# A change to a kernel

A Trainium2 kernel in raw Bass. Each change is traced through the code before it is run; then its result is given, and at the end why.

## The inputs

From the reference program:

~~~python
kernel_name = 'mk_gnn_preln_d4_gnn_r32_1f10a5'
~~~

The reference program's inputs, by name, type and shape:

~~~text
x: float32 [3125, 32]
src: int32 [53125]
dst: int32 [53125]
edge_attr_16: float32 [53125, 16]
edge_type_20: int32 [53125]
L0_gnn_V1: float32 [8, 32, 32]
L0_gnn_a1: float32 [20, 8]
L0_gnn_loop1: float32 [32, 32]
L0_gnn_b1: float32 [32]
L0_gnn_V2: float32 [8, 32, 32]
L0_gnn_a2: float32 [20, 8]
L0_gnn_loop2: float32 [32, 32]
L0_gnn_b2: float32 [32]
L2_gnn_W1f: float32 [80, 64]
L2_gnn_b1f: float32 [64]
L2_gnn_W2f: float32 [64, 32]
L2_gnn_b2f: float32 [32]
L2_gnn_W1b: float32 [80, 64]
L2_gnn_b1b: float32 [64]
L2_gnn_W2b: float32 [64, 32]
L2_gnn_b2b: float32 [32]
L2_gnn_W1n: float32 [64, 64]
L2_gnn_b1n: float32 [64]
L2_gnn_W2n: float32 [64, 32]
L2_gnn_b2n: float32 [32]
L3_gnn_Wq: float32 [32, 32]
L3_gnn_Wk: float32 [32, 32]
L3_gnn_Wv: float32 [32, 32]
L3_gnn_Wo: float32 [32, 32]
~~~

## The kernel

This version passes the check below. Parts that the changes do not touch are left out, as marked.

~~~python
from contextlib import ExitStack
import concourse.bass as bass
from concourse import mybir
ALU = mybir.AluOpType
ACT = mybir.ActivationFunctionType
F32 = mybir.dt.float32
BF16 = mybir.dt.bfloat16
F16 = mybir.dt.float16
I32 = mybir.dt.int32
U32 = mybir.dt.uint32
AX_X = mybir.AxisListType.X
P = 128
N = 3125
E = 53125
R = 20
# ... lines 16 to 19 left out
HEADS, DH = 4, 8
# ... lines 21 to 24 left out
EP = P
EC = (E + P - 1) // P
FULL = EC - 1
REST = E - P * FULL
G = 8
BUFS = 5
T = ((E - NB) // P + NB + BUFS * G - 1) // (BUFS * G) * (BUFS * G)
ROUNDS = T // G // BUFS
ONE, DSTL, SRC, TYPE, REC = FE, FE + 1, FE + 2, FE + 3, FE + 4
SB = 4
QJ = (NB // 4) * P + LAST
# ... lines 36 to 41 stand in the diff
    def done(self, instruction):
        instruction.then_inc(self.sem, 1)
        self.count += 1
        self.eng.wait_ge(self.sem, self.base + self.count)
# ... lines 46 to 52 left out
    def stage(function, i, k, behind, *more):
        i, k = i + (k - behind) // BUFS, (k - behind) % BUFS
        if not isinstance(i, int) or 0 <= i < rounds:
            function(i, i * BUFS + k, k, *more)
    return stage
def load_aligned(eng, unused, regs, table, first):
    before = first % 4
    eng.load(unused[0:before] + regs, table[:, first - before:first + len(regs)])
def top(x):
    v = x.bitcast(BF16)
    dims = " ".join(f"d{i}" for i in range(1, len(x.shape) - 1))
    v = v.rearrange(f"p {dims} (x two) -> p {dims} x two", two=2)
    return v[(slice(None),) * (len(x.shape)) + (1,)]
def split_parts(dve, v, x):
    v.done(dve.tensor_tensor(x[:, 1], x[:, 0], top(x[:, 0]), ALU.subtract))
    return dve.tensor_tensor(x[:, 2], x[:, 1], top(x[:, 1]), ALU.subtract)
def build(nc, a, out):
    ctx = ExitStack()
    def sb(stack, name, shape, dt=F32):
        return stack.enter_context(nc.sbuf_tensor(name, shape, dt))
    def ps(stack, name, shape, dt=F32):
        return stack.enter_context(nc.psum_tensor(name, shape, dt))
    taken = []
    def sem(stack, name):
        taken.append(stack.enter_context(nc.semaphore(name)))
        return taken[-1]
    def clear_semaphores():
        with nc.Block() as block:
            @block.gpsimd
            def _(pool):
                numbers = sorted(x.num for x in taken)
                first = numbers[0]
                for n, following in zip(numbers, numbers[1:] + [None]):
                    if following != n + 1:
                        pool.sem_clear(range(first, n + 1))
                        first = following
        taken.clear()
    with ctx:
# ... lines 91 to 98 left out
        s = {
            "ident": sb(ctx, "ident", [P, P]),
            "identb": sb(ctx, "identb", [P, P], BF16),
            "iota": sb(ctx, "iota", [P, P]),
            "iotab": sb(ctx, "iota_bf16", [P, P], BF16),
# ... lines 104 to 110 left out
            "dstl": sb(ctx, "dst_in_block", [P, T]),
            "dcol": sb(ctx, "dst_columns", [1, 2, T], I32),
            "last_tile": sb(ctx, "last_tiles", [1, NB], I32),
            "any_tile": sb(ctx, "any_tiles", [1, NB]),
            "idx_src": sb(ctx, "src_indices", [P, T], U32),
            "node": sb(ctx, "node_numbers", [P, NB]),
            "lane": sb(ctx, "lane_number", [P, 1]),
            "begin": sb(ctx, "block_begins", [P, T]),
# ... lines 119 to 124 stand in the diff
        with ExitStack() as with_records:
            s["rec"] = sb(with_records, "records", [P, T, REC])
            with ExitStack() as first:
                s["idx_msg"] = sb(first, "message_indices", [P, T], U32)
                s["w_term"] = sb(first, "w_rel_term", [F, R, F])
                second = relation_weights(a, s, sb, sem, first, 2)
# ... lines 131 to 137 left out
        clear_semaphores()
        attention_layer(nc, a, s, d, out, sb, ps, sem)
def nodes_in(sp, tile, dram, signal):
# ... lines 141 to 151 stand in the diff
        records_staged = sem(st, "records_staged")
        W, load_weights, make_weights, w_ready = relation_weights(a, s, sb, sem, st, 1)
        with ExitStack() as st2:
            mask = sb(st2, "block_mask", [EP, NB, EC])
            rank = sb(st2, "rank", [EP, NB, EC])
# ... lines 157 to 183 left out
            with nc.Block() as block:
                @block.sync
                def _(sp):
# ... lines 187 to 189 left out
                    sp.dma_start(dst[:, 0:FULL], a["dst"][whole].rearrange("(p c) -> p c", p=P)).then_inc(loaded, 16)
# ... lines 191 to 208 left out
                def _(pool):
# ... lines 210 to 222 left out
                    for m in (s["ident"], s["identb"]):
                        pool.affine_select(out=m[:], in_=m[:], compare_op=ALU.not_equal, fill=1.0, base=0,
                                           pattern=[[-1, P]], channel_multiplier=1).then_inc(consts, 1)
                    pool.affine_select(out=below[:], in_=below[:], compare_op=ALU.is_ge, fill=1.0, base=0,
                                       pattern=[[-1, P]], channel_multiplier=1).then_inc(consts, 1)
# ... lines 228 to 301 left out
                def _(pe):
# ... lines 303 to 305 left out
                    pe.matmul(pcnt[:, NB:2 * NB], below[0:EP, :], cnt[:], start=False, stop=True,
                              skip_group_check=True).then_inc(counts_ready, 1)
# ... lines 308 to 312 left out
                        .then_inc(tmap, 1)
        with ExitStack() as st2:
# ... lines 315 to 320 stand in the diff
                    pool.wait_ge(records_staged, 2)
                    for c in range(EC):
                        pool.indirect_dma_start(
                            out=d["sorted"], out_offset=bass.IndirectOffsetOnAxis(ap=row[:, c:c + 1], axis=0),
                            in_=stage[:, c, :], in_offset=None).then_inc(sent[c % SB], 16)
                    for g in range(SB):
                        pool.wait_ge(sent[g], 16 * len(range(g, EC, SB)))
# ... lines 328 to 331 left out
                def _(dve):
                    make_weights(dve)
# ... lines 334 to 339 stand in the diff
                    tiles["pe"](pe)
                @block.sync
                def _(sp):
                    front["sp"](sp)
def block_limits(s, sb, ps, sem, st):
# ... lines 345 to 347 left out
    vs, ready, rep = (sem(st, f"limits_{n}") for n in ("steps", "ready", "replicated"))
    def dve_part(dve):
        v = Steps(dve, vs)
        v.done(dve.tensor_copy(dblk[:], s["dcol"][:, 1, :]))
        v.done(dve.memset(edge[:], NEG))
        v.done(dve.tensor_tensor(edge[:, 1:T], dblk[:, 1:T], dblk[:, 0:T - 1], ALU.not_equal))
        v.done(dve.tensor_scalar(edge[:, 1:T], edge[:, 1:T], NEG, None, ALU.mult))
        dve.tensor_copy(edge[:, T:2 * T - 1], edge[:, 1:T]).then_inc(ready, 1)
        dve.wait_ge(rep, 1)
        v.done(dve.tensor_copy(s["begin"][:], po[0][:, 0:T]))
        dve.tensor_copy(s["end"][:], po[1][:, 0:T])
        dve.tensor_scalar(s["keep"][:], s["begin"][:], 0.0, None, ALU.is_equal)
        dve.tensor_copy(s["anyt"][:], po[0][:, T:T + NB])
    def pe_part(pe):
        pe.wait_ge(ready, 1)
        pe.matmul(po[0][:, 0:T], s["ones"][0:1, :], edge[:, 0:T], start=True, stop=True)
        pe.matmul(po[0][:, T:T + NB], s["ones"][0:1, :], s["any_tile"][:], start=False, stop=True,
                  skip_group_check=True)
# ... lines 366 to 370 left out
def edge_indices(s, d, sb, sem, st):
    f = sb(st, "index_scratch", [P, T])
    back = [sem(st, f"records_back{c}") for c in range(PARTS)]
    vs, ready = (sem(st, f"index_{n}") for n in ("steps", "ready"))
# ... lines 375 to 380 left out
    def dve_part(dve):
        v = Steps(dve, vs)
        for c in range(PARTS):
            sl = slice(c * PT_, (c + 1) * PT_)
            dve.wait_ge(back[c], 16)
            v.done(dve.tensor_scalar(f[:, sl], s["rec"][:, sl, SRC], float(R), None, ALU.mult))
            dve.tensor_tensor(s["idx_msg"][:, sl], f[:, sl], s["rec"][:, sl, TYPE], ALU.add).then_inc(ready, 1)
        v.done(dve.tensor_copy(s["dstl"][:], s["rec"][:, :, DSTL]))
        v.done(dve.tensor_copy(s["idx_src"][:], s["rec"][:, :, SRC]))
# ... lines 390 to 405 left out
    v.done(dve.scalar_tensor_tensor(out=h3, in0=c3, scalar=0.0, in1=bc(3), op0=ALU.max, op1=ALU.mult))
# ... lines 407 to 447 left out
def table_stage(nc, a, s, d, sb, ps, sem, st, layer, W, w_ready):
# ... lines 449 to 451 left out
    py = [[ps(st, f"p_message{layer}{i}{j}", [P, BANK]) for j in range(2)] for i in range(2)]
    x_in, x_zeroed = (sem(st, f"{n}{layer}") for n in ("x_in", "x_zeroed"))
    h_ready, vs, ln_var, ln_std = (sem(st, f"{n}{layer}") for n in ("h_ready", "vsteps", "ln_var", "ln_std"))
    turned, taken, made = (sem(st, f"{n}{layer}") for n in ("turned", "taken", "messages_made"))
# ... lines 456 to 468 left out
    def dve_part(dve, beside=lambda b: None):
        v = Steps(dve, vs)
        if layer == 1:
            dve.memset(s["x"][:], 0.0).then_inc(x_zeroed, 1)
            v.done(dve.memset(s["hT"][F:F + 1, :], 1.0))
            dve.wait_ge(x_in, 32)
            norm_vector(dve, s, v, ln_var, ln_std)
        dve.sem_inc(h_ready, 1)
        copy_transposed(dve, dve.tensor_copy, s, pt, turned, taken)
        for b in range(NB):
            dve.wait_ge(made, b + 1)
            if b >= 2:
                dve.wait_ge(out[b % 2], 16 * (b // 2))
            dve.tensor_copy(y[b % 2][:, 0:half], py[b % 2][0][:, 0:half]).then_inc(got[0], 1)
            beside(b)
# ... lines 484 to 506 left out
RG, RPT, RBUFS = 11, 3, 6
RGT = RG - RPT
RGROUPS = T // RG
assert RGROUPS * RG == T
RW = RPT * P
MIDDLE = NP_ // 2
CHUNKS = (T + P - 1) // P
FIFTHS = 5
def edge_rows(s, d, sb, sem, st, pt):
    srcf = sb(st, "source_centred", [P, T])
    typf = sb(st, "type_float", [P, T])
    turned = [sb(st, f"{n}_turned", [P, CHUNKS, P], F16) for n in ("src", "type")]
    ready, done, copied, out = (sem(st, f"edge_rows_{n}") for n in ("ready", "done", "copied", "out"))
    def dve_part(dve):
        dve.tensor_scalar(srcf[:], s["rec"][:, :, SRC], float(-MIDDLE), None, ALU.add).then_inc(ready, 1)
        dve.tensor_copy(typf[:], s["rec"][:, :, TYPE]).then_inc(ready, 1)
        for i in range(2):
            dve.wait_ge(done, i + 1)
            for c in range(CHUNKS):
                m = min(P, T - c * P)
                last = dve.tensor_copy(turned[i][0:m, c, :], pt[0:m, i * BANK + c * P:i * BANK + (c + 1) * P])
            last.then_inc(copied, 1)
# ... lines 529 to 545 left out
def add_up_pass(nc, a, s, d, sb, ps, sem, k, init, finish):
    name = f"rel{k}"
    with ExitStack() as st:
        acc = ps(st, f"{name}_acc", [P, 2 * BANK])
        parts = init(st, acc)
        with ExitStack() as st1:
            rows = [sb(st1, f"{name}_rows{b}", [P, RGT, F]) for b in range(RBUFS)]
            hot = [sb(st1, f"{name}_onehot{b}", [P, RG, P]) for b in range(RBUFS)]
# ... lines 554 to 621 left out
                    v.done(dve.tensor_copy(lanes[:], s["iota"][:]))
# ... lines 623 to 637 left out
                    def onehots(g, lo, hi):
                        b = g % RBUFS
                        if g >= RBUFS and lo == 0:
                            dve.wait_ge(used, g - RBUFS + 1)
                        last = dve.tensor_tensor(hot[b][:, lo:hi, :], lanes[:].unsqueeze(1).to_broadcast([P, hi - lo, P]),
                                                 s["dstl"][:, g * RG + lo:g * RG + hi].unsqueeze(2)
                                                 .to_broadcast([P, hi - lo, P]), ALU.is_equal)
                        if hi == RG:
                            last.then_inc(hot_ready, 1)
# ... lines 647 to 661 left out
                        dve.tensor_scalar(kinds[g % 2][:], typs[g % RBUFS][:], s["lane"][0:R, 0:1], None, ALU.is_equal)\
# ... lines 663 to 804 left out
        vs, ln_var, ln_std, h_ready, h_out = (sem(st, f"{n}_{tag}") for n in
                                              ("res_steps", "ln_var", "ln_std", "h_ready", "h_out"))
# ... lines 807 to 822 left out
def sum_layer(nc, a, s, d, sb, ps, sem, more):
    G, PT, bufs = 11, 4, 4
    rounds = T // G // bufs
    assert rounds * bufs * G == T
    GT = G - PT
# ... lines 828 to 832 left out
        zeroed, vs = (sem(st, f"sum_{n}") for n in ("zeroed", "steps"))
# ... lines 834 to 877 left out
                    v.done(dve.tensor_copy(lanes[:], s["iota"][:]))
# ... lines 879 to 883 left out
                    def onehots(out, first, n):
                        return dve.tensor_tensor(out, lanes[:].unsqueeze(1).to_broadcast([P, n, P]),
                                                 s["dstl"][:, first:first + n].unsqueeze(2).to_broadcast([P, n, P]),
                                                 ALU.is_equal)
# ... lines 888 to 994 left out
    w_in, w_zero, steps, const = (sem(st, f"flow_{n}") for n in ("weights_in", "w2_zeroed", "front_steps", "iota_made"))
# ... lines 996 to 1015 left out
    def dve_part(dve):
        v = Steps(dve, steps)
        dve.memset(f["W2"][:], 0.0).then_inc(w_zero, 1)
        v.done(dve.memset(f["zeros"][:], 0.0))
        v.done(dve.memset(f["total"][:], 0.0))
        v.done(dve.tensor_copy(si[:], s["rec"][:, :, SRC]))
        v.done(dve.tensor_scalar(si2[:], si[:], 9, 7, ALU.arith_shift_right, ALU.logical_shift_left))
        v.done(dve.tensor_copy(sf[:], si2[:]))
        v.done(dve.tensor_scalar(si2[:], si[:], P - 1, None, ALU.bitwise_and))
        v.done(dve.tensor_copy(f["srcj"][:], si2[:]))
        v.done(dve.tensor_tensor(f["srcj"][:], f["srcj"][:], sf[:], ALU.add))
        v.done(dve.tensor_scalar(si2[:], si[:], 7, None, ALU.arith_shift_right))
        v.done(dve.tensor_scalar(si2[:], si2[:], 3, None, ALU.bitwise_and))
        v.done(dve.tensor_copy(sf[:], si2[:]))
        for q in range(4):
            dve.scalar_tensor_tensor(out=f["qm"][:, :, q], in0=sf[:], scalar=float(q), in1=s["rec"][:, :, ONE],
                                     op0=ALU.is_equal, op1=ALU.mult)
# ... lines 1033 to 1036 left out
def flow_layer(nc, a, s, d, sb, ps, sem, front):
    G = 4
    rounds = T // G // BUFS
    stage = stages(rounds)
    with ExitStack() as st:
# ... lines 1042 to 1046 left out
        with ExitStack() as st2:
            ibuf = [sb(st2, f"flow_index{b}", [P, G], U32) for b in range(BUFS)]
            hot = [sb(st2, f"flow_onehot{b}", [P, G, P], BF16) for b in range(BUFS)]
            X = [sb(st2, f"flow_x{b}", [P, G, XW]) for b in range(BUFS)]
# ... lines 1051 to 1068 left out
            with nc.Block() as block:
# ... lines 1070 to 1088 left out
                        dve.tensor_copy(ibuf[b][:], s["idx_src"][:, bass.ds(g * G, G)]).then_inc(indexed, 1)
                        for t in range(G):
                            last = dve.tensor_scalar(hot[b][:, t, :], s["iotab"][:],
                                                     s["dstl"][:, bass.ds(g * G + t, 1)], None, ALU.is_equal)
# ... lines 1093 to 1122 left out
                def _(act):
# ... lines 1124 to 1126 left out
                    def onehots(i, g, b):
                        act.wait_ge(ot_done, g + 1)
                        act.copy(OT[:].rearrange("p t e -> p (t e)"), pOT[:, 0:G * P]).then_inc(ot_copied, 1)
# ... lines 1130 to 1147 left out
                def _(pe):
                    regs = [[pe.alloc_register(f"flow_col{b}{t}") for t in range(G)] for b in range(BUFS)]
                    cols = {}
                    def turn_onehots(i, g, b):
                        pe.wait_ge(hot_ready, g + 1)
                        for t in range(G):
                            last = pe.transpose(pOT[:, t * P:(t + 1) * P], hot[b][:, t, :], s["identb"][:])
                        last.then_inc(ot_done, 1)
# ... lines 1156 to 1213 left out
        with ExitStack() as st2:
# ... lines 1215 to 1218 left out
            vs, b_ready, b_turned, b_taken, t_turned, t_taken, h_done, h_ready, o_done, ln_var, ln_std, x_ready, h_out = (
                sem(st2, f"node_{n}") for n in ("steps", "back_ready", "back_turned", "back_taken", "turned", "taken",
                                                "hidden_done", "hidden_ready", "out_done", "ln_var", "ln_std",
                                                "x_ready", "h_out"))
            with nc.Block() as block:
# ... lines 1224 to 1245 left out
                def _(act):
                    for c in range(TURNS):
                        n = min(4, NB - 4 * c) * P
                        act.wait_ge(h_done, c + 1)
                        act.activation(HT[0:HID, 4 * P * c:4 * P * c + n], po[0:HID, (c % 2) * BANK:(c % 2) * BANK + n],
                                       ACT.Relu, bias=bn1[:, 0:1]).then_inc(h_ready, 1)
# ... lines 1252 to 1256 left out
                def _(pe):
                    pe.wait_ge(b_ready, 1)
                    for c in range(TURNS):
# ... lines 1260 to 1262 left out
                        pe.transpose(px[c % 2][0:n, 0:P], back[:, c * P:c * P + n], s["ident"][:]).then_inc(b_turned, 1)
# ... lines 1264 to 1272 left out
                    for c in range(TURNS):
# ... lines 1274 to 1277 left out
                        if c >= 2:
                            pe.wait_ge(h_ready, c - 1)
                        pe.matmul(po[0:HID, (c % 2) * BANK:(c % 2) * BANK + n], Wn1[:], FT[c % 2][:, 0:n],
                                  start=True, stop=True).then_inc(h_done, 1)
                    pe.wait_ge(h_ready, TURNS)
# ... lines 1283 to 1286 left out
                    last.then_inc(o_done, 1)
def attention_layer(nc, a, s, d, out, sb, ps, sem):
    with ExitStack() as st:
        q = sb(st, "att_q_parts", [P, 3, NB * F])
# ... lines 1291 to 1325 stand in the diff
                        sp.dma_start(Wp[:, i * F:(i + 1) * F], a[f"L3_gnn_{n}"]).then_inc(w_in, 16)
                    sp.dma_start(Wo[:], a["L3_gnn_Wo"]).then_inc(w_in, 16)
                    sp.wait_ge(kv_taken, TURNS)
                    sp.dma_start(d["kv"].rearrange("(b p) f -> p b f", p=P),
                                 kv[:].rearrange("p (b f) -> p b f", f=2 * F)).then_inc(kv_out, 16)
                    sp.wait_ge(kv_out, 16)
# ... lines 1332 to 1337 stand in the diff
                        dve.wait_ge(q_done, c + 1)
                        dve.tensor_copy(kv[:, 8 * F * c:8 * F * c + 2 * F * n].rearrange("p (b f) -> p b f", b=n),
                                        pp[c % 2][:, 0:3 * F * n].rearrange("p (b f) -> p b f", b=n)[:, :, F:3 * F])\
                            .then_inc(kv_taken, 1)
                        dve.tensor_scalar(q[:, 0, 4 * F * c:4 * F * c + F * n].rearrange("p (b f) -> p b f", b=n),
                                          pp[c % 2][:, 0:3 * F * n].rearrange("p (b f) -> p b f", b=n)[:, :, 0:F],
# ... lines 1344 to 1352 stand in the diff
                    pe.wait_ge(taken, TURNS)
                    pe.wait_ge(w_in, 64)
                    for c in range(TURNS):
                        if c >= 2:
                            pe.wait_ge(q_taken, c - 1)
                            pe.wait_ge(kv_taken, c - 1)
                        for b in range(4 * c, min(4 * c + 4, NB)):
                            last = pe.matmul(pp[c % 2][:, 3 * F * (b % 4):3 * F * (b % 4 + 1)],
# ... lines 1361 to 1390 stand in the diff
            stage = stages(ROUNDS)
            with nc.Block() as block:
                @block.gpsimd
                def _(pool):
                    with pool.Fori(0, ROUNDS) as i:
                        for b in range(BUFS):
                            pool.wait_ge(indexed, i * BUFS + b + 1)
                            pool.sem_inc(go, 1)
                            for t in range(G):
                                pool.indirect_dma_start(
                                    out=KV[b][:, t, :], out_offset=None, in_=d["kv"],
                                    in_offset=bass.IndirectOffsetOnAxis(ap=ibuf[b][:, t:t + 1], axis=0))\
                                    .then_inc(gathered[b], 16)
                @block.vector
                def _(dve):
# ... lines 1406 to 1426 stand in the diff
                            dve.wait_ge(max_kept, g + 1)
                        for t in tiles:
                            dve.wait_ge(score_done, g * G + t + 1)
                            dve.tensor_reduce(tm[b][:, 0, t, :], pR[t % PR][:].rearrange("p (h e) -> p h e", h=HEADS),
                                              AX_X, ALU.max).then_inc(max_ready, 1)
                    def maxima_parts(i, g, b):
                        dve.wait_ge(max_ready, g * G + G + PR)
                        split_parts(dve, Steps(dve, ts, g), tm[b][:]).then_inc(tparts_ready, 1)
                    def gaps(i, g, b):
                        dve.wait_ge(rows_done, g + 1)
                        dve.tensor_reduce(rowmax[:], pO[:, 0:3 * G * HEADS]
# ... lines 1438 to 1444 stand in the diff
                        v.done(dve.tensor_tensor(msg[b][:, 0, :, 0:F].rearrange("p t (h e) -> p t h e", e=DH),
                                                 KV[b][:, :, F:2 * F].rearrange("p t (h e) -> p t h e", e=DH),
                                                 msg[b][:, 0, :, F:OW].unsqueeze(3).to_broadcast([P, G, HEADS, DH]),
                                                 ALU.mult))
                        split_parts(dve, v, msg[b][:]).then_inc(mparts_ready, 1)
                    def step(i, k):
# ... lines 1451 to 1476 stand in the diff
                    def keep_maxima(i, g, b):
                        act.wait_ge(max_ready, g * G + G + PR)
                        act.copy(tmax[:, bass.ds(g * G, G), :], tm[b][:, 0]).then_inc(max_kept, 1)
                    def keep_sums(i, g, b):
                        act.wait_ge(o_done, g + 1 + BUFS)
                        act.copy(O[:, bass.ds(g * G, G), :].rearrange("p t w -> p (t w)"), pO[:, 0:G * OW])\
# ... lines 1483 to 1507 stand in the diff
                                last = pe.matmul(pQ[:, t * F:(t + 1) * F], OT[b][:, t, :], top(q[:])[:, k, bass.ds(c, F)],
                                                 start=(k == 0), stop=(k == 2))
                        if tiles[-1] == G - 1:
                            last.then_inc(q_done, 1)
# ... lines 1512 to 1528 stand in the diff
                        for t in range(G):
                            last = pe.matmul(pO[:, t * 3 * HEADS:(t + 1) * 3 * HEADS], OT[b][:, t, :],
                                             top(tm[b][:])[:, :, t, :], start=True, stop=True)
# ... lines 1532 to 1537 stand in the diff
                                                 start=(k == 0), stop=(k == 2))
                        last.then_inc(o_done, 1)
# ... lines 1540 to 1557 stand in the diff
            begin, end, keep, anyt = (s[n] for n in ("begin", "end", "keep", "anyt"))
            m1 = sb(st2, "max_so_far", [P, HEADS, T])
            m2 = sb(st2, "max_of_block", [P, HEADS, T])
            w = sb(st2, "tile_weight", [P, T, HEADS])
            den = sb(st2, "softmax_sum", [P, NB, HEADS])
# ... lines 1563 to 1567 left out
            vs, gap, wexp, att_ready, turned, taken, o_done, x_ready, x_out = (
                sem(st2, f"join_{n}") for n in ("steps", "gap_ready", "exp_ready",
# ... lines 1570 to 1572 left out
            with nc.Block() as block:
                @block.vector
                def _(dve):
# ... lines 1576 to 1584 left out
                    dve.tensor_tensor(w[:], tmax[:], m2[:].rearrange("p h t -> p t h"), ALU.subtract).then_inc(gap, 1)
# ... lines 1586 to 1596 left out
                    flat = O[:].rearrange("p t w -> p (t w)")
                    for b in range(NB):
                        at = dve.snap(regs[b], min_val=0, max_val=(T - 1) * OW)
# ... lines 1600 to 1661 left out
~~~

## The check

Each version is built for the chip and then run in the instruction-level simulator with its race detector on. The run must end, and the outputs must be finite and agree with the reference within bounds. A version can fail by a data race, a semaphore race, a deadlock, NaN or inf, wrong values, a read of memory that it has not written, or a refusal by the build. The simulator fills memory that was never written with NaN and refuses most reads of bytes that still belong to an earlier tile.

## Change 1, to the kernel above

~~~diff
--- before.py
+++ after.py
@@ -36,6 +36,13 @@
 NEG = -1.0e30
 OW = F + HEADS
 BANK = 512
+CODE = 6
+HALF = G // 2
+DIGITS = (8, 4, 4)
+LOW = DIGITS[1] * DIGITS[2]
+NDIGITS = sum(DIGITS)
+SROWS = HALF * NDIGITS + 3 * HALF * HEADS
+assert DIGITS[0] * DIGITS[1] * DIGITS[2] == P and SROWS <= P
 class Steps:
     def __init__(self, eng, sem, base=0):
         self.eng, self.sem, self.base, self.count = eng, sem, base, 0
@@ -119,6 +126,9 @@
             "end": sb(ctx, "block_ends", [P, T]),
             "keep": sb(ctx, "block_goes_on", [P, T]),
             "anyt": sb(ctx, "any_tile_rows", [P, NB]),
+            "lane_code": sb(ctx, "lane_codes", [CODE * G, G, P], BF16),
+            "score_pick": sb(ctx, "score_pick", [SROWS, HALF, P], BF16),
+            "head_rows": sb(ctx, "head_rows", [SROWS, HEADS]),
         }
         s["moved"] = {name: [ctx.enter_context(nc.semaphore(f"{name}_moved{b}")) for b in range(max(BUFS, RBUFS))]
                          for name in ("sort", "rel1", "rel2", "sum", "flow", "att")}
@@ -141,11 +151,72 @@
     sp.dma_start(tile[:, 0:(NB - 1) * F].rearrange("p (b f) -> p b f", f=F),
                  dram[0:(NB - 1) * P, :].rearrange("(b p) f -> p b f", p=P)).then_inc(signal, 16)
     sp.dma_start(tile[0:LAST, (NB - 1) * F:NB * F], dram[(NB - 1) * P:N, :]).then_inc(signal, 16)
+def attention_constants(s, sb, sem, st):
+    n2 = sb(st, "lane_pieces", [P, 2, P])
+    n2i = sb(st, "lane_int", [P, P], I32)
+    part = sb(st, "lane_pieces_int", [P, 2, P], I32)
+    row = sb(st, "lane_code_rows", [CODE * G, CODE, P])
+    code = sb(st, "lane_code_of_row", [CODE * G, P])
+    of_row = sb(st, "code_of_row", [CODE * G, CODE])
+    of_tile = sb(st, "code_tile_of_row", [CODE * G, G])
+    digit = sb(st, "digit_of_row", [P, NDIGITS])
+    tile = sb(st, "score_tile_of_row", [P, 2, HALF])
+    kinds = sb(st, "score_tile_kinds", [P, HALF, 3])
+    is_part = sb(st, "row_is_score", [P, 1])
+    base = sb(st, "score_pick_base", [P, 3, P])
+    vs = sem(st, "attention_constant_steps")
+    K, D = CODE * G, HALF * NDIGITS
+    def dve_part(dve):
+        v = Steps(dve, vs)
+        ident = s["ident"]
+        iota = s["iota"][0:K, :]
+        v.done(dve.tensor_copy(n2i[0:K, :], iota))
+        dve.tensor_scalar(part[0:K, 0, :], n2i[0:K, :], 4, None, ALU.arith_shift_right)
+        v.done(dve.tensor_scalar(part[0:K, 1, :], n2i[0:K, :], LOW - 1, None, ALU.bitwise_and))
+        v.done(dve.tensor_copy(n2[0:K], part[0:K]))
+        dve.tensor_scalar(row[:, 0:2, :], n2[0:K], 2.0, None, ALU.mult)
+        dve.memset(row[:, 2:4, :], -1.0)
+        v.done(dve.tensor_tensor(n2[0:K], n2[0:K], n2[0:K], ALU.mult))
+        dve.tensor_scalar(row[:, 4, :], n2[0:K, 0, :], -1.0, None, ALU.mult)
+        dve.tensor_scalar(row[:, 5, :], n2[0:K, 1, :], -1.0, 1.0, ALU.mult, ALU.add)
+        eye = ident[0:K, 0:K]
+        dve.tensor_reduce(of_row[:], eye.rearrange("p (t j) -> p j t", j=CODE), AX_X, ALU.add)
+        v.done(dve.tensor_reduce(of_tile[:], eye.rearrange("p (t j) -> p t j", j=CODE), AX_X, ALU.add))
+        v.done(dve.tensor_scalar(code[:], row[:, 0, :], of_row[:, 0:1], None, ALU.mult))
+        for j in range(1, CODE):
+            v.done(dve.scalar_tensor_tensor(out=code[:], in0=row[:, j, :], scalar=of_row[:, j:j + 1], in1=code[:],
+                                            op0=ALU.mult, op1=ALU.add))
+        for t in range(G):
+            dve.tensor_scalar(s["lane_code"][:, t, :], code[:], of_tile[:, t:t + 1], None, ALU.mult)
+        S = SROWS
+        digits, scores = ident[0:S, 0:D], ident[0:S, D:S]
+        dve.tensor_reduce(digit[0:S, :], digits.rearrange("p (t v) -> p v t", v=NDIGITS), AX_X, ALU.add)
+        dve.tensor_reduce(tile[0:S, 0, :], digits.rearrange("p (t v) -> p t v", v=NDIGITS), AX_X, ALU.add)
+        dve.tensor_reduce(kinds[0:S], scores.rearrange("p (k t h) -> p t k h", k=3, h=HEADS), AX_X, ALU.add)
+        dve.tensor_reduce(is_part[0:S, :], scores, AX_X, ALU.add)
+        v.done(dve.tensor_reduce(s["head_rows"][:], scores.rearrange("p (n h) -> p h n", h=HEADS), AX_X, ALU.add))
+        v.done(dve.memset(s["head_rows"][0:D, :], 1.0))
+        dve.tensor_reduce(tile[0:S, 1, :], kinds[0:S], AX_X, ALU.add)
+        first = 0
+        for i, n in enumerate(DIGITS):
+            inner = DIGITS[1] * DIGITS[2] if i == 0 else DIGITS[2] if i == 1 else 1
+            for x in range(P // (n * inner)):
+                at = base[0:S, i, x * n * inner:(x + 1) * n * inner].rearrange("p (v e) -> p v e", v=n)
+                last = dve.tensor_copy(at, digit[0:S, first:first + n].unsqueeze(2).to_broadcast([S, n, inner]))
+            first += n
+        v.done(last)
+        v.done(dve.tensor_tensor(base[0:S, 0, :], base[0:S, 0, :], base[0:S, 1, :], ALU.add))
+        v.done(dve.tensor_tensor(base[0:S, 0, :], base[0:S, 0, :], base[0:S, 2, :], ALU.add))
+        dve.tensor_scalar(base[0:S, 0, :], base[0:S, 0, :], -NEG, is_part[0:S, 0:1], ALU.mult, ALU.add)
+        v.done(dve.tensor_tensor(tile[0:S, 0, :], tile[0:S, 0, :], tile[0:S, 1, :], ALU.add))
+        for t in range(HALF):
+            dve.tensor_scalar(s["score_pick"][:, t, :], base[0:S, 0, :], tile[0:S, 0, t:t + 1], None, ALU.mult)
+    return dve_part
 def sort_edges(nc, a, s, d, sb, ps, sem, second):
     with ExitStack() as st:
         stage = sb(st, "stage", [EP, EC, REC])
-        dst = sb(st, "dst_in", [EP, EC], I32)
-        src = sb(st, "src_in", [EP, EC], I32)
+        dst = s["idx_msg"][:].bitcast(I32)[:, 0:EC]
+        src = s["idx_src"][:].bitcast(I32)[:, 0:EC]
         typ = s["dstl"][:].bitcast(I32)[:, 0:EC]
         row = sb(st, "sorted_row", [EP, EC], U32)
         counts_ready = sem(st, "counts_ready")
@@ -315,6 +386,7 @@
             sent = s["moved"]["sort"]
             front = table_stage(nc, a, s, d, sb, ps, sem, st2, 1, W, w_ready)
             tiles = block_limits(s, sb, ps, sem, st2)
+            constants = attention_constants(s, sb, sem, st2)
             with nc.Block() as block:
                 @block.gpsimd
                 def _(pool):
@@ -334,6 +406,7 @@
                     front["dve"](dve)
                     second[2](dve)
                     tiles["dve"](dve)
+                    constants(dve)
                 @block.tensor
                 def _(pe):
                     front["pe"](pe)
@@ -1291,35 +1364,36 @@
         Wo = sb(st, "att_wo", [F, F])
         tmax = sb(st, "tile_max", [P, T, HEADS])
         O = sb(st, "tile_sums", [P, T, OW])
-        pick = sb(st, "att_pick", [3 * G * HEADS, G, P], BF16)
-        only = sb(st, "att_head_rows", [3 * G * HEADS, HEADS])
-        negb = sb(st, "att_mask_bias", [P, 1])
+        pick, only, lane_code = s["score_pick"], s["head_rows"], s["lane_code"]
+        code = sb(st, "att_edge_codes", [P, T, CODE], BF16)
+        digits = sb(st, "att_edge_digits", [P, T, NDIGITS], BF16)
         w_in = sem(st, "att_weights_in")
         with ExitStack() as st2:
             Wp = sb(st2, "att_wqkv", [F, 3 * F])
             kv = sb(st2, "att_kv", [P, NB * 2 * F])
-            heads = sb(st2, "att_head_of_row", [3 * G * HEADS, HEADS, 3 * G])
+            lane = sb(st2, "att_lane_int", [P, T], I32)
+            piece = [sb(st2, f"att_lane_piece{i}", [P, T], I32) for i in range(4)]
+            low = sb(st2, "att_lane_low", [P, T])
+            digit = [sb(st2, f"att_lane_digit{i}", [P, T]) for i in range(3)]
             qs = sem(st2, "att_q_steps")
             pt = [ps(st2, f"p_att_turn{i}", [P, BANK]) for i in range(2)]
             pp = [ps(st2, f"p_att_qkv{i}", [P, BANK]) for i in range(2)]
-            turned, taken, q_done, q_taken, kv_out, kv_taken, h_ready, pre = (
+            turned, taken, q_done, q_taken, kv_out, kv_taken, h_ready, lanes_split, ls = (
                 sem(st2, f"att_{n}") for n in
-                ("turned", "taken", "qkv_done", "q_taken", "kv_out", "kv_taken", "h_ready", "prepared"))
+                ("turned", "taken", "qkv_done", "q_taken", "kv_out", "kv_taken", "h_ready", "lanes_split", "lane_steps"))
             with nc.Block() as block:
                 @block.gpsimd
                 def _(pool):
-                    pool.memset(heads[:], 0.0).then_inc(pre, 1)
-                    pool.memset(pick[:], 0.0).then_inc(pre, 1)
-                    pool.wait_ge(pre, 2)
-                    pool.affine_select(out=heads[:], in_=heads[:], compare_op=ALU.not_equal, fill=1.0, base=0,
-                                       pattern=[[-1, HEADS], [-HEADS, 3 * G]], channel_multiplier=1).then_inc(pre, 1)
-                    for n in range(3 * HEADS):
-                        pool.wait_ge(pre, n + 3)
-                        k, h = divmod(n, HEADS)
-                        pool.affine_select(out=pick[:], in_=pick[:], compare_op=ALU.not_equal, fill=1.0,
-                                           base=-k * G * HEADS - h, pattern=[[-HEADS, G], [0, P]],
-                                           channel_multiplier=1).then_inc(pre, 1)
-                    pool.memset(negb[:], NEG)
+                    pool.wait_ge(lanes_split, 4)
+                    for i, x in enumerate((digit[0], low)):
+                        pool.tensor_copy(code[:, :, i], x[:])
+                        pool.tensor_tensor(code[:, :, 2 + i], x[:], x[:], ALU.mult)
+                    pool.memset(code[:, :, 4:CODE], 1.0)
+                    first = 0
+                    for i, n in enumerate(DIGITS):
+                        for x in range(n):
+                            pool.tensor_scalar(digits[:, :, first + x], digit[i][:], float(x), 1.0, ALU.is_equal, ALU.subtract)
+                        first += n
                 @block.sync
                 def _(sp):
                     for i, n in enumerate(("Wq", "Wk", "Wv")):
@@ -1332,6 +1406,14 @@
                 @block.vector
                 def _(dve):
                     dve.sem_inc(h_ready, 1)
+                    v = Steps(dve, ls)
+                    v.done(dve.tensor_copy(lane[:], s["dstl"][:]))
+                    dve.tensor_scalar(piece[0][:], lane[:], 4, None, ALU.arith_shift_right)
+                    dve.tensor_scalar(piece[1][:], lane[:], 2, DIGITS[1] - 1, ALU.arith_shift_right, ALU.bitwise_and)
+                    dve.tensor_scalar(piece[2][:], lane[:], DIGITS[2] - 1, None, ALU.bitwise_and)
+                    v.done(dve.tensor_scalar(piece[3][:], lane[:], LOW - 1, None, ALU.bitwise_and))
+                    for x, y in zip(digit + [low], piece):
+                        dve.tensor_copy(x[:], y[:]).then_inc(lanes_split, 1)
                     copy_transposed(dve, dve.tensor_copy, s, pt, turned, taken)
                     for c in range(TURNS):
                         n = min(4, NB - 4 * c)
@@ -1344,9 +1426,7 @@
                                           float(DH) ** -0.5, None, ALU.mult).then_inc(q_taken, 1)
                     dve.wait_ge(q_taken, TURNS)
                     v = Steps(dve, qs)
-                    v.done(split_parts(dve, v, q[:]))
-                    dve.wait_ge(pre, 3)
-                    dve.tensor_reduce(only[:], heads[:], AX_X, ALU.add)
+                    split_parts(dve, v, q[:])
                 @block.tensor
                 def _(pe):
                     transpose_nodes(pe, s, pt, h_ready, turned, taken)
@@ -1361,30 +1441,30 @@
                                              s["hT"][0:F, b * P:(b + 1) * P], Wp[:], start=True, stop=True)
                         last.then_inc(q_done, 1)
         with ExitStack() as st2:
-            PR = 4
+            PR = 3
             ibuf = [sb(st2, f"att_index{b}", [P, G], U32) for b in range(BUFS)]
             hot = [sb(st2, f"att_onehot{b}", [P, G, P], BF16) for b in range(BUFS)]
             KV = [sb(st2, f"att_kv_rows{b}", [P, G, 2 * F]) for b in range(BUFS)]
             OT = [sb(st2, f"att_onehot_turned{b}", [P, G, P], BF16) for b in range(BUFS)]
-            away = [sb(st2, f"att_mask{b}", [P, G, P], BF16) for b in range(BUFS)]
+            codeT = [sb(st2, f"att_codes_turned{b}", [CODE * G, P], BF16) for b in range(BUFS)]
             prod = sb(st2, "att_products", [P, G, F])
-            sc = [sb(st2, f"att_scores{b}", [P, 3, G, HEADS]) for b in range(BUFS)]
-            partT = [sb(st2, f"att_parts_turned{b}", [3 * G * HEADS, HEADS, P], BF16) for b in range(BUFS)]
+            sc = [sb(st2, f"att_scores{b}", [P, 2, SROWS]) for b in range(BUFS)]
+            partT = [sb(st2, f"att_parts_turned{b}", [SROWS, 2, HEADS, P], BF16) for b in range(BUFS)]
             rowmax = sb(st2, "att_row_max", [P, G, HEADS])
             gap = sb(st2, "att_gap", [P, G, HEADS])
             msg = [sb(st2, f"att_messages{b}", [P, 3, G, OW]) for b in range(BUFS)]
             tm = [sb(st2, f"att_tile_max{b}", [P, 3, G, HEADS]) for b in range(BUFS)]
-            pOT = ps(st2, "p_att_onehot", [P, 2 * BANK], BF16)
+            pOT = [ps(st2, f"p_att_onehot{i}", [P, BANK]) for i in range(2)]
             pQ = ps(st2, "p_att_rows", [P, BANK])
             pP = ps(st2, "p_att_parts", [P, 2 * BANK], BF16)
             pR = [ps(st2, f"p_att_scores{t}", [P, BANK]) for t in range(PR)]
             pO = ps(st2, "p_att_sums", [P, BANK])
-            (indexed, hot_ready, go, ot_done, ot_copied, q_done, vs, parts_ready, parts_turned, parts_copied,
-             score_done, max_ready, rows_done, gap_ready, e_ready, msg_ready, o_done, o_copied, max_kept, go_pe,
+            (indexed, code_turned, go, hot_done, hot_copied, q_done, vs, parts_ready, parts_turned, parts_copied,
+             code_copied, score_done, max_ready, rows_done, gap_ready, e_ready, msg_ready, o_done, o_copied, max_kept, go_pe,
              tparts_ready, mparts_ready, ts, mst, row_ready) = (
                 sem(st2, f"attp_{n}") for n in
-                ("indexed", "hot_ready", "waits", "ot_done", "ot_copied", "q_done", "steps", "parts_ready",
-                 "parts_turned", "parts_copied", "score_done", "max_ready", "rows_done", "gap_ready", "e_ready",
+                ("indexed", "code_turned", "waits", "hot_done", "hot_copied", "q_done", "steps", "parts_ready",
+                 "parts_turned", "parts_copied", "code_copied", "score_done", "max_ready", "rows_done", "gap_ready", "e_ready",
                  "msg_ready", "o_done", "o_copied", "max_kept", "tensor_waits",
                  "max_parts", "message_parts", "max_steps", "message_steps", "row_max_ready"))
             gathered = s["moved"]["att"]
@@ -1406,21 +1486,17 @@
                     VS = 3
                     def indices(i, g, b):
                         dve.tensor_copy(ibuf[b][:], s["idx_src"][:, bass.ds(g * G, G)]).then_inc(indexed, 1)
-                    def onehots(i, g, b):
-                        dve.wait_ge(o_done, g + 1)
-                        for t in range(G):
-                            last = dve.tensor_scalar(hot[b][:, t, :], s["iotab"][:],
-                                                     s["dstl"][:, bass.ds(g * G + t, 1)], None, ALU.is_equal)
-                        last.then_inc(hot_ready, 1)
+                    at = lambda b, k: sc[b][:, :, HALF * NDIGITS + k * HALF * HEADS:HALF * NDIGITS + (k + 1) * HALF * HEADS]
                     def scores(i, g, b):
                         v = Steps(dve, vs, g * VS)
                         dve.wait_ge(gathered[b], i * (16 * G) + 16 * G)
                         dve.wait_ge(q_done, g + 1)
                         v.done(dve.tensor_tensor(prod[:], pQ[:, 0:G * F].rearrange("p (t f) -> p t f", f=F),
                                                  KV[b][:, :, 0:F], ALU.mult))
-                        v.done(dve.tensor_reduce(sc[b][:, 0].rearrange("p t h -> p (t h)"),
-                                                 prod[:].rearrange("p t (h e) -> p (t h) e", e=DH), AX_X, ALU.add))
-                        split_parts(dve, v, sc[b][:]).then_inc(parts_ready, 1)
+                        v.done(dve.tensor_reduce(at(b, 0),
+                                                 prod[:].rearrange("p (a t) (h e) -> p a (t h) e", a=2, e=DH), AX_X, ALU.add))
+                        v.done(dve.tensor_tensor(at(b, 1), at(b, 0), top(at(b, 0)), ALU.subtract))
+                        dve.tensor_tensor(at(b, 2), at(b, 1), top(at(b, 1)), ALU.subtract).then_inc(parts_ready, 1)
                         assert v.count == VS
                     def maxima(i, g, b, tiles):
                         if tiles[0] == 0:
@@ -1438,7 +1514,9 @@
                                           .rearrange("p (t k h) -> p t h k", k=3, h=HEADS), AX_X, ALU.add)\
                             .then_inc(row_ready, 1)
                         dve.wait_ge(row_ready, g + 1)
-                        dve.tensor_tensor(gap[:], sc[b][:, 0], rowmax[:], ALU.subtract).then_inc(gap_ready, 1)
+                        dve.tensor_tensor(gap[:].rearrange("p (a t) h -> p a (t h)", a=2), at(b, 0),
+                                          rowmax[:].rearrange("p (a t) h -> p a (t h)", a=2), ALU.subtract)\
+                            .then_inc(gap_ready, 1)
                     def messages(i, g, b):
                         dve.wait_ge(e_ready, g + 1)
                         v = Steps(dve, mst, g * 2)
@@ -1451,26 +1529,32 @@
                         stage(indices, i, k, 0)
                         stage(maxima, i, k, 2, range(0, G // 2))
                         stage(gaps, i, k, 3)
-                        stage(onehots, i, k, 0)
+                        stage(scores, i, k, 1)
                         stage(messages, i, k, 3)
-                        stage(scores, i, k, 1)
                         stage(maxima, i, k, 2, range(G // 2, G))
                         stage(maxima_parts, i, k, 2)
                     pipeline(dve, ROUNDS, step, 3)
                 @block.scalar
                 def _(act):
-                    def masks(i, g, b):
-                        act.wait_ge(ot_done, g + 1)
-                        flat = lambda x: x[:].rearrange("p t e -> p (t e)")
-                        act.copy(flat(OT[b]), pOT[:]).then_inc(ot_copied, 1)
-                        act.activation(flat(away[b]), pOT[:], ACT.Identity, scale=-NEG, bias=negb[:, 0:1])\
-                            .then_inc(ot_copied, 1)
+                    def codes(i, g, b):
+                        act.wait_ge(code_turned, g + 1)
+                        act.copy(codeT[b][:], pP[0:CODE * G, 0:P]).then_inc(code_copied, 1)
+                        act.copy(sc[b][:, :, 0:HALF * NDIGITS],
+                                 digits[:, bass.ds(g * G, G), :].rearrange("p (a t) v -> p a (t v)", a=2))                            .then_inc(code_copied, 1)
+                    def onehots(i, g, b):
+                        act.wait_ge(o_done, g + 1)
+                        for n in range(4):
+                            out = (OT if n < 2 else hot)[b][:, n % 2 * HALF:(n % 2 + 1) * HALF, :]
+                            act.wait_ge(hot_done, g * 4 + n + 1)
+                            act.activation(out.rearrange("p t e -> p (t e)"), pOT[n % 2][:], ACT.Relu)\
+                                .then_inc(hot_copied, 1)
                     def parts(i, g, b):
                         act.wait_ge(parts_turned, g + 1)
-                        for h in range(HEADS):
-                            last = act.activation(partT[b][:, h, :], pP[0:3 * G * HEADS, 0:P], ACT.Copy,
-                                                  scale=only[:, h:h + 1])
-                        last.then_inc(parts_copied, 1)
+                        for x in range(2):
+                            for h in range(HEADS):
+                                last = act.activation(partT[b][:, x, h, :], pP[0:SROWS, (1 + x) * P:(2 + x) * P], ACT.Copy,
+                                                      scale=only[:, h:h + 1])
+                            last.then_inc(parts_copied, 1)
                     def exponentials(i, g, b):
                         act.wait_ge(gap_ready, g + 1)
                         act.activation(msg[b][:, 0, :, F:OW], gap[:], ACT.Exp).then_inc(e_ready, 1)
@@ -1483,25 +1567,38 @@
                             .then_inc(o_copied, 1)
                     act.sem_inc(max_kept, BUFS)
                     def step(i, k):
+                        stage(codes, i, k, 0)
                         stage(exponentials, i, k, 3)
-                        stage(masks, i, k, 0)
+                        stage(onehots, i, k, 0)
                         stage(parts, i, k, 1)
+                        stage(keep_maxima, i, k, 2)
                         stage(keep_sums, i, k, 3)
-                        stage(keep_maxima, i, k, 2)
                     pipeline(act, ROUNDS, step, 3)
                 @block.tensor
                 def _(pe):
                     regs = [pe.alloc_register(f"att_col{t}") for t in range(G)]
-                    def turn_onehots(i, g, b):
-                        pe.wait_ge(hot_ready, g + 1)
-                        for t in range(G):
-                            last = pe.transpose(pOT[:, t * P:(t + 1) * P], hot[b][:, t, :], s["identb"][:])
-                        last.then_inc(ot_done, 1)
+                    def turn_codes(i, g, b):
+                        pe.wait_ge(parts_copied, g * 2 + 2)
+                        pe.transpose(pP[0:CODE * G, 0:P], code[:, bass.ds(g * G, G), :].rearrange("p t j -> p (t j)"),
+                                     s["identb"][:]).then_inc(code_turned, 1)
+                    def onehots(i, g, b, n):
+                        if n == 0:
+                            pe.wait_ge(code_copied, g * 2 + 1)
+                        pe.wait_ge(hot_copied, g * 4 + n + 1)
+                        x = n % 2 * HALF
+                        if n < 2:
+                            for t in range(HALF):
+                                last = pe.matmul(pOT[n % 2][:, t * P:(t + 1) * P], lane_code[:, x + t, :], codeT[b][:],
+                                                 start=True, stop=True)
+                        else:
+                            last = pe.matmul(pOT[n % 2][:], codeT[b][:],
+                                             lane_code[:, x:x + HALF, :].rearrange("p t e -> p (t e)"), start=True, stop=True)
+                        last.then_inc(hot_done, 1)
                     def load_columns(i, g, b):
                         pe.load(regs, s["dcol"][0:1, 0, bass.ds(g * G, G)])
                     def pick_q(i, g, b, tiles):
                         if tiles[0] == 0:
-                            pe.wait_ge(ot_copied, g * 2 + 2)
+                            pe.wait_ge(hot_copied, g * 4 + 4)
                         for t in tiles:
                             c = pe.snap(regs[t], min_val=0, max_val=(NB - 1) * F)
                             for k in range(3):
@@ -1512,17 +1609,16 @@
                     def turn_parts(i, g, b):
                         pe.wait_ge(parts_ready, g + 1)
                         pe.sem_inc(go_pe, 1)
-                        pe.transpose(pP[0:3 * G * HEADS, 0:P], top(sc[b][:].rearrange("p k t h -> p (k t h)")),
-                                     s["identb"][:]).then_inc(parts_turned, 1)
+                        pe.wait_ge(code_copied, g * 2 + 2)
+                        for x in range(2):
+                            last = pe.transpose(pP[0:SROWS, (1 + x) * P:(2 + x) * P], top(sc[b][:])[:, x, :], s["identb"][:])
+                        last.then_inc(parts_turned, 1)
                     def masked_scores(i, g, b, t):
-                        if t == 0:
-                            pe.wait_ge(parts_copied, g + 1)
-                        pe.wait_ge(max_ready, g * G + t + 1)
-                        r = pR[t % PR][:].rearrange("p (h e) -> p h e", h=HEADS)
-                        pe.matmul(r, s["identb"][:], away[b][:, t, :].unsqueeze(1).to_broadcast([P, HEADS, P]),
-                                  start=True, stop=False, skip_group_check=True)
-                        pe.matmul(r, pick[:, t, :], partT[b][:], start=False, stop=True, skip_group_check=True)\
-                            .then_inc(score_done, 1)
+                        if t % HALF == 0:
+                            pe.wait_ge(parts_copied, g * 2 + t // HALF + 5)
+                        pe.wait_ge(max_ready, g * G + t + (2 if t < G % PR else 1))
+                        pe.matmul(pR[t % PR][:].rearrange("p (h e) -> p h e", h=HEADS), pick[:, t % HALF, :],
+                                  partT[b][:, t // HALF], start=True, stop=True).then_inc(score_done, 1)
                     def pick_maxima(i, g, b):
                         pe.wait_ge(tparts_ready, g + 1)
                         pe.wait_ge(o_copied, g + 1)
@@ -1532,6 +1628,7 @@
                         last.then_inc(rows_done, 1)
                     def add_up(i, g, b):
                         pe.wait_ge(mparts_ready, g + 1)
+                        pe.wait_ge(hot_copied, g * 4 + 6)
                         for t in range(G):
                             for k in range(3):
                                 last = pe.matmul(pO[:, t * OW:(t + 1) * OW], hot[b][:, t, :], top(msg[b][:])[:, k, t, :],
@@ -1540,18 +1637,21 @@
                     pe.sem_inc(o_done, BUFS)
                     pe.sem_inc(o_copied, 1)
                     pe.sem_inc(max_ready, PR)
+                    pe.sem_inc(hot_copied, 2)
+                    pe.sem_inc(parts_copied, 4)
                     def step(i, k):
-                        for t in range(G // 2):
+                        for t in range(HALF):
                             stage(masked_scores, i, k, 2, t)
-                            if t == G // 2 - 1:
+                            if t == HALF - 2:
+                                stage(turn_codes, i, k, 0)
+                            if t == HALF - 1:
                                 stage(pick_maxima, i, k, 3)
                             stage(pick_q, i, k, 1, (2 * t, 2 * t + 1))
-                        for t in range(G // 2, G):
+                        for t in range(HALF, G):
                             stage(masked_scores, i, k, 2, t)
-                            if t == G // 2 + 1:
-                                stage(turn_onehots, i, k, 0)
+                            stage(onehots, i, k, 0, t - HALF)
+                        stage(turn_parts, i, k, 1)
                         stage(add_up, i, k, 3)
-                        stage(turn_parts, i, k, 1)
                         stage(load_columns, i, k, 0)
                     pipeline(pe, ROUNDS, step, 3)
         with ExitStack() as st2:
~~~

### Trace

1. Hunks in order.
 - Constants: CODE=6, HALF=4, DIGITS (8,4,4), LOW=16, NDIGITS=16, SROWS=64+48=112.
 - New persistent `lane_code` [48,8,128], `score_pick` [112,4,128], `head_rows` [112,4].
 - New `attention_constants`, run on DVE after `tiles["dve"]`.
 - `dst`/`src` become views of `idx_msg`/`idx_src`.
 - Attention preparation: Pool builds `code` and `digits`; `pre` goes, `lanes_split` and `ls` come.
 - Main loop: PR 4→3, `pOT` two fp32 banks, `codeT` replaces `away`, `sc` [P,2,112], `partT` [112,2,4,128]. DVE `onehots` is removed; PE and ACT now make both one-hots.

2. Sizes. T=(414+25+39)//40*40=440, ROUNDS=11, EC=416≤440, so the views fit. `EP = P`. PSUM: pOT 2, pQ 1, pP 1 (1024 bf16=2 KiB), pR 3, pO 1 = 8 banks. The loop's SBUF growth, globals aside, is `code` 5280 + `digits` 14080 + `partT` +5120 + `sc` +2560, less `away` −8960 net of `codeT`, less `pick` 2048: about 16 KB. The printed attention tiles come to about 167 KB (F=32), the globals to perhaps 44 KB; some allocations are left out, so no exact total can be formed. In the sort scope the views save 3328 bytes against 3088 added.

3. Aliased views: does anything write `idx_src` while `src` is live? `edge_indices` writes both index tiles after `back[c]`, records read back from DRAM, hence after the sort has used them. The left-out sort lines are not guessed at; `typ` already lives in `dstl` in this way.

4. Constants. Rows of `row`: 2·n1, 2·n2, −1, −1, −n1², 1−n2². `code` columns: d1, low, d1², low², 1, 1. The product is 1−(n1−d1)²−(n2−low)², which Relu makes a one-hot. The largest magnitude is 225, exact in bf16. For an out-of-range lane such as −1 or 128, d1 is −1 or 8 and the value is at most 0, so no match, as before.

5. DVE hazards there: `part`, `n2`, `code`, `base` and `tile` are each read after a `v.done` on the same or a later instruction. `v.done(last)` covers every copy into `base`. `head_rows` is reduced over all 112 rows, waited for, then rows 0:64 set to 1, so every row is written.

6. Mask arithmetic. A digit row of `partT` is (equal)−1; `score_pick` holds 1e30 where the lane has that digit, plus 1 on score rows. A matching lane gets 0 plus three score parts; others get −1e30, −2e30 or −3e30. Does the unequal floor matter? Lanes with edges in a tile have real maxima. An edgeless lane has zero sums, so its weight 0 or 1 multiplies 0, and 0·(−3e30) stays finite. The join's left-out lines receive the same kind of finite floor.

7. `lanes_split`: four copies in the order digit0, digit1, digit2, low, and Pool waits for 4. Pool touches SBUF only. It writes columns 0..5 of `code` and all 16 of `digits`; the block end orders them before the loop. The removed `pre` guarded only `heads`, `pick` and `only`; `pick` and `only` are now built earlier.

8. `pP`, one bank shared by codes and parts, PE against ACT. `turn_codes(g)` waits `parts_copied ≥ 2g+2`, seeded 4: at g=0, 2≤4; at g=2, 6, meaning parts(0) copied; generally parts(g−2), and the latest earlier `turn_parts` is g−2. Can `turn_parts(s−1)` write while ACT reads codes(s)? Its own wait is only 2s, but `onehots(s,0)` earlier in the step waited `code_copied ≥ 2s+1`, ACT's first copy. The other half: parts(s−1) is covered by `turn_codes(s+1)` waiting 2s+4.

9. `pOT`: PE waits `hot_copied ≥ 4g+n+1`, seeded 2, so copy 4g+n−2, the previous user of that bank, is finished. `pick_q` at 4g+4 has both OT halves; `add_up` at 4g+6 has all four. ACT overwrites OT and hot after `o_done ≥ g+1`, seeded 5: add_up(g−5) done, and MATMULs complete in program order as the Trainium skill's TensorE page states.

10. `pR` with three slots: tile t=0 reuses the slot of t=6 of the previous group, needing 8g−1 reductions; the wait 8g+2 less seed 3 is 8g−1. t=1: 8g+3−3=8g. t=2: 8g, stricter than needed. t=3: 8g+4−3=8g+1. t=7: 8g+8−3=8g+5. First group: waits 2, 3, 3 against seed 3. `keep_maxima` uses 8g+8+PR, consistent.

11. Deadlock, steady step s. PE masked tile 7 now needs DVE to reduce tile 4, which DVE does after gaps(s−3), scores(s−1) and messages(s−3). Gaps needs `pick_maxima(s−3)`, issued at t=3. Scores needs `pick_q` to tile 7, also at t=3. Messages needs ACT's exponentials(s−3), queued behind codes(s), which needs `turn_codes(s)` issued at t=2. All precede tile 7. `onehots(s,2)` needs ACT copy 0, behind exponentials; add_up(s−5) is already done. Then `turn_parts(s−1)`, `add_up(s−3)`, ACT parts, keep_maxima and keep_sums run. No cycle. In the prologue, seeds meet every wait that stands for a group before the first; in the last trips, `turn_parts` waits 2g+2, already reached.

12. The removed DVE `onehots` carried `wait_ge(o_done, g + 1)`. Did it protect `msg`? ACT's exponentials(s−3) follow keep_sums(s−4), which waits for add_up(s−4); DVE messages then wait `e_ready`. `tm` is covered by `rows_done` of older groups, and `ibuf` by `gathered` in scores.

13. `sc` and `codeT`: ACT's digit copy for g follows `code_turned(g)`, after turn_parts(g−5) on PE. Scores(g) waits `q_done(g)`, itself behind the one-hot copies that follow the digit copy on ACT. `turn_parts` waits both `parts_ready` and 2g+2. `partT` waits: 2g+t//4+5 is seed 4 plus 2g plus 1 or 2.

14. Operand rules: transposes write bf16 into bf16 `pP`, unit step, even 128; matmuls write fp32, at most 512 columns. The shift-then-and pair is integer throughout. The semaphore tuple has 26 names for 26 strings, in matching order.

15. Weighing: every suspicion above closed. The riskiest new access is `turn_parts` writing `pP` beside ACT's code copy, closed by `pe.wait_ge(code_copied, g * 2 + 1)` in `onehots`. What remains is the left-out space and sort lines. The forecast is that the version passes.

Verdict before the run: it passes the check (chance of passing: 82 in 100).

### Result

The version passed the check. It also gave the right result on a Trainium2 chip.

## Why change 1 passed

A near version failed with a data race:

~~~text
RaceCondition: Single-core race (core 0)
WRITE(head_rows) without proper synchronization with prior op WRITE(head_rows) which is DVE instruction #204, but this WRITE is only synchronized with DVE instructions through #191.
Prior Instruction I-1822 : DVE TensorReduce out=[dt.float32@head_rows_set:[[4, 112], [1, 4]]] in=[dt.float32@ident_set+64:[[128, 112], [1, 4], [4, 12]]] op=AluOpType.add axis=AxisListType.X 
Current Instruction I-1823 : DVE Memset out=[dt.float32@head_rows_set:[[4, 64], [1, 4]]] mode=Const constant=1065353216  update:S[attention_constant_steps]++1
~~~

From that version to this one:

~~~diff
--- before.py
+++ after.py
@@ -195,5 +195,5 @@
         dve.tensor_reduce(kinds[0:S], scores.rearrange("p (k t h) -> p t k h", k=3, h=HEADS), AX_X, ALU.add)
         dve.tensor_reduce(is_part[0:S, :], scores, AX_X, ALU.add)
-        dve.tensor_reduce(s["head_rows"][:], scores.rearrange("p (n h) -> p h n", h=HEADS), AX_X, ALU.add)
+        v.done(dve.tensor_reduce(s["head_rows"][:], scores.rearrange("p (n h) -> p h n", h=HEADS), AX_X, ALU.add))
         v.done(dve.memset(s["head_rows"][0:D, :], 1.0))
         dve.tensor_reduce(tile[0:S, 1, :], kinds[0:S], AX_X, ALU.add)
@@ -1579,4 +1579,5 @@
                     regs = [pe.alloc_register(f"att_col{t}") for t in range(G)]
                     def turn_codes(i, g, b):
+                        pe.wait_ge(parts_copied, g * 2 + 2)
                         pe.transpose(pP[0:CODE * G, 0:P], code[:, bass.ds(g * G, G), :].rearrange("p t j -> p (t j)"),
                                      s["identb"][:]).then_inc(code_turned, 1)
@@ -1615,5 +1616,5 @@
                     def masked_scores(i, g, b, t):
                         if t % HALF == 0:
-                            pe.wait_ge(parts_copied, g * 2 + t // HALF + 1)
+                            pe.wait_ge(parts_copied, g * 2 + t // HALF + 5)
                         pe.wait_ge(max_ready, g * G + t + (2 if t < G % PR else 1))
                         pe.matmul(pR[t % PR][:].rearrange("p (h e) -> p h e", h=HEADS), pick[:, t % HALF, :],
@@ -1638,8 +1639,9 @@
                     pe.sem_inc(max_ready, PR)
                     pe.sem_inc(hot_copied, 2)
+                    pe.sem_inc(parts_copied, 4)
                     def step(i, k):
                         for t in range(HALF):
                             stage(masked_scores, i, k, 2, t)
-                            if t == 0:
+                            if t == HALF - 2:
                                 stage(turn_codes, i, k, 0)
                             if t == HALF - 1:
~~~

The easiest place to break is `head_rows`, which two DVE instructions write in turn. The reduction fills all 112 rows, then `dve.memset(s["head_rows"][0:D, :], 1.0)` rewrites rows 0 to 63. `v.done(dve.tensor_reduce(s["head_rows"][:], ...))` puts a semaphore wait between them.

The near version lacked that `v.done`, and its message names exactly this pair: TensorReduce I-1822 (DVE #204), then Memset I-1823 on 64 rows with constant 1065353216, which is 1.0. "Synchronized ... through #191" recounts from the code. The last wait before the pair closes the `code` loop. Eight `lane_code` writes and five reductions follow, and 191 + 13 = 204.

The deciding rule comes from the message: for two DVE instructions, program order alone does not order two overlapping writes. The Trainium skill's VectorE page measures the hazard only for a read after a write, where the DRAIN gives no safety. What the unguarded pair would do on a chip is not run.

The other new risk is the single bank `pP`, shared by code and score transposes. `pe.wait_ge(parts_copied, g * 2 + 2)` with seed 4 holds `turn_codes(g)` until both copies of group g−2 are finished. `pe.wait_ge(code_copied, g * 2 + 1)` in `onehots` guards the ACT code copy.

The trace in hindsight. The forecast was right. Step 5 decided it: "reduced over all 112 rows, waited for, then rows 0:64 set to 1" is the wait whose absence failed the near version.

Recounted and holding: 440 tiles, the 16032-byte sum behind "about 16 KB", 8 banks, the `pR` waits 8g−1, 8g, 8g+1 and 8g+5, the `pP` waits, and 26 semaphore names.

Step 15 ranked `turn_parts` as riskiest; the near run instead stopped at `head_rows`, which step 5 had already closed.

Step 2's "perhaps 44 KB" is a guess, and step 3's sort lines and step 6's join lines are left out. The result settles for this run that the space fits, the aliased views are safe, and the unequal mask floors give right values.

To carry over. When constants are built by a long run of DVE instructions, check every overlapping rewrite of the same tile for a semaphore wait, write after write included, since the checker does not accept queue order between two DVE writes. When one PSUM bank serves two producers, count the wait for both readers.
